# A change to a kernel

A Trainium2 kernel in raw Bass. Each change is traced through the code before it is run; then its result is given, and at the end why.

## The inputs

The reference program's inputs, by name, type and shape:

~~~text
L0_attn_x: float32 [16, 256, 128]
L0_attn_w_in: float32 [384, 128]
L0_attn_w_out: float32 [128, 128]
L0_ffn_gate_w: float32 [8, 128]
L0_ffn_wg: float32 [8, 128, 176]
L0_ffn_wu: float32 [8, 128, 176]
L0_ffn_wd: float32 [8, 176, 128]
L0_ffn_swg: float32 [128, 352]
L0_ffn_swu: float32 [128, 352]
L0_ffn_swd: float32 [352, 128]
L1_attn_Wq: float32 [128, 128]
L1_attn_bq: float32 [128]
L1_attn_Wk: float32 [128, 128]
L1_attn_bk: float32 [128]
L1_attn_Wv: float32 [128, 128]
L1_attn_bv: float32 [128]
L1_attn_Wo: float32 [128, 128]
L1_attn_bo: float32 [128]
L1_attn_rel_bias: float32 [16, 257]
L1_ffn_wqkv: float32 [2, 128, 1536]
L1_ffn_q_scale: float32 [2, 64]
L1_ffn_k_scale: float32 [2, 64]
L1_ffn_wo: float32 [2, 512, 128]
L1_ffn_ln_g: float32 [2, 128]
L1_ffn_ln_b: float32 [2, 128]
L1_ffn_w1: float32 [2, 128, 682]
L1_ffn_b1: float32 [2, 682]
L1_ffn_w2: float32 [2, 341, 128]
L1_ffn_b2: float32 [2, 128]
~~~

## The kernel

This version passes the check below. Parts that the changes do not touch are left out, as marked.

~~~python
import numpy as np
import concourse.bass as bass
from concourse import mybir
from contextlib import ExitStack
F32 = mybir.dt.float32
F32R = mybir.dt.float32r
BF16 = mybir.dt.bfloat16
I32 = mybir.dt.int32
ALU = mybir.AluOpType
ACT = mybir.ActivationFunctionType
AX = mybir.AxisListType
P = 128
NBATCH, SEQ = 16, 256
TPB = SEQ // P
NT = NBATCH * TPB
H, D = 16, 8
WIN = 64
NE, INTER, SHARED = 8, 176, 352
ROUTED = NE * INTER
FEAT = ROUTED + SHARED
FH, FD = 8, 64
INNER = FH * FD
HID = 341
# ... lines 24 to 29 left out
def window_masks():
# ... lines 31 to 34 left out
    first = valid & ((np.arange(P)[:, None] >= WIN) | (k >= WIN))
    return np.stack([first, valid], 1), delta
def shape_constants():
# ... lines 38 to 41 left out
    bias = slopes[None, :, None] * delta[:, None, :].astype(np.float32)
    l0_table = np.where(valid[:, :, None, :], bias[:, None], MASKED).astype(np.float32)
    half = np.arange(0, FD, 2, dtype=np.float32)
# ... lines 45 to 48 left out
    power = (t - SEQ // 2) / np.float32(WIN // 2)
    scale = base[None, :] ** power[:, None]
    scale = np.concatenate([scale, scale], -1).astype(np.float32)
    sign = np.where(np.arange(FD) < FD // 2, -1.0, 1.0).astype(np.float32)
    cos, sin = np.cos(freqs), np.sin(freqs) * sign
    rot = np.stack([cos * scale * 8.0, sin * scale * 8.0, cos / scale, sin / scale], 1)
    rotary = rot.reshape(TPB, P, 4, FD).transpose(1, 0, 2, 3).astype(np.float32)
    select = np.zeros((NE, ROUTED), np.float32)
    select[np.arange(ROUTED) // INTER, np.arange(ROUTED)] = 1.0
    below = (np.arange(NE)[None, :] < np.arange(NE)[:, None]).astype(np.float32)
    return {
        "c_ident": np.eye(P, dtype=np.float32),
        "c_flip": np.eye(P, dtype=np.float32)[::-1].copy(),
        "c_l0_table": l0_table,
# ... lines 63 to 69 stand in the diff
    ctx = ExitStack()
    with ctx:
        X = ctx.enter_context(nc.sbuf_tensor("X", [P, NT, P], F32))
        Y = ctx.enter_context(nc.sbuf_tensor("Y", [P, NT, P], F32))
        S = ctx.enter_context(nc.sbuf_tensor("S", [P, NT, P], F32))
        ident = ctx.enter_context(nc.sbuf_tensor("ident", [P, P], F32))
        wparts = ctx.enter_context(nc.sbuf_tensor("wparts", [P, NT, 3 * NE], F32))
        wgu = ctx.enter_context(nc.sbuf_tensor("wgu", [P, 2, FEAT], F32))
# ... lines 78 to 80 left out
        ps = ctx.enter_context(nc.psum_tensor("ps", [P, 8, 512], F32))
        skew = nc.dram_tensor("skew_scratch", (H, 512), F32, kind="Internal").ap()
        load_inputs(nc, t, X, ident, wgu, wd, sel, experts_loaded)
# ... lines 84 to 91 left out
def load_inputs(nc, t, X, ident, wgu, wd, sel, experts_loaded):
    NR, full = ROUTED // P, SHARED // P
    with nc.semaphore("x_loaded") as x_loaded, nc.Block() as block:
        @block.sync
        def _(sp):
            xv = t["L0_attn_x"].rearrange("b (t p) e -> p (b t) e", p=P)
            for q in range(4):
                sp.dma_start(X[:, 8 * q:8 * q + 8, :], xv[:, 8 * q:8 * q + 8, :]).then_inc(x_loaded, 16)
            sp.dma_start(ident[:, :], t["c_ident"]).then_inc(x_loaded, 16)
# ... lines 101 to 111 left out
def rsqrt(nc, dve, r, v, tmp):
    nc.vector.tensor_scalar(r.bitcast(I32), v.bitcast(I32), -0.5, RSQRT_MAGIC, ALU.mult, ALU.add)
    dve.drain()
    for _ in range(3):
        nc.vector.scalar_tensor_tensor(tmp, v, -0.5, r, ALU.mult, ALU.mult)
        dve.drain()
        nc.vector.tensor_tensor(tmp, tmp, r, ALU.mult)
        dve.drain()
        nc.vector.scalar_tensor_tensor(r, tmp, 1.5, r, ALU.add, ALU.mult)
        dve.drain()
# ... lines 122 to 133 left out
def layernorm(nc, name, X, Y):
    with ExitStack() as c:
# ... lines 136 to 141 left out
        def _(dve):
# ... lines 143 to 151 left out
def router(nc, t, ps, ident, Y, wparts):
    with ExitStack() as c:
# ... lines 154 to 156 left out
        xs = c.enter_context(nc.sbuf_tensor("r_xs", [P, 4, P], F32))
        xT = c.enter_context(nc.sbuf_tensor("r_xT", [P, 512], F32))
        lg = c.enter_context(nc.sbuf_tensor("r_lg", [P, NT, NE], F32))
# ... lines 160 to 165 left out
        sem = lambda n: c.enter_context(nc.semaphore("r_" + n))
        loaded, gate_T, gate_sb, staged, x_T, x_sb, logits, lg_sb, shifted, exped = map(sem, (
# ... lines 168 to 172 left out
        def _(sp):
# ... lines 174 to 178 left out
        def _(pool):
# ... lines 180 to 183 left out
        def _(pe):
# ... lines 185 to 200 left out
        def _(act):
            act.wait_ge(gate_T, 1)
            nc.scalar.activation(gwT[:, :], ps[:, 0, 0:NE], ACT.Copy).then_inc(gate_sb, 1)
            with act.Fori(0, ROUNDS) as i:
                act.wait_ge(x_T, i + 1 + START)
                act.wait_ge(logits, i + START)
                nc.scalar.activation(xT[:, :], ps[:, 1, :], ACT.Copy).then_inc(x_sb, 1)
            act.wait_ge(shifted, 1)
            nc.scalar.activation(lg[:], lg[:], ACT.Exp).then_inc(exped, 1)
        @block.vector
        def _(dve):
# ... lines 212 to 215 left out
            dve.drain()
            bc = lambda a: a[:, :].unsqueeze(2).broadcast_to([P, NT, NE])
            nc.vector.tensor_reduce(st[:, :], lg[:], AX.X, ALU.max)
            dve.drain()
            nc.vector.tensor_tensor(lg[:], lg[:], bc(st), ALU.subtract).then_inc(shifted, 1)
            dve.wait_ge(exped, 1)
            nc.vector.tensor_reduce(st[:, :], lg[:], AX.X, ALU.add)
            dve.drain()
            nc.vector.reciprocal(st[:, :], st[:, :])
            dve.drain()
            nc.vector.tensor_tensor(lg[:], lg[:], bc(st), ALU.mult)
            dve.drain()
            other = lg[:].unsqueeze(2).broadcast_to([P, NT, NE, NE])
            own = lg[:].unsqueeze(3).broadcast_to([P, NT, NE, NE])
# ... lines 230 to 232 left out
            dve.drain()
            dve.wait_ge(loaded, 32)
            nc.vector.tensor_tensor(eq[:], eq[:], lower, ALU.mult)
            dve.drain()
            nc.vector.tensor_tensor(gt[:], gt[:], eq[:], ALU.add)
            dve.drain()
            nc.vector.tensor_reduce(rank[:], gt[:], AX.X, ALU.add)
            dve.drain()
            nc.vector.tensor_scalar(rank[:], rank[:], 1.5, None, ALU.is_lt)
            dve.drain()
            nc.vector.tensor_tensor(wdense[:], lg[:], rank[:], ALU.mult)
            dve.drain()
            nc.vector.tensor_reduce(st[:, :], wdense[:], AX.X, ALU.add)
            dve.drain()
            nc.vector.tensor_scalar(st[:, :], st[:, :], 1e-20, None, ALU.add)
            dve.drain()
            nc.vector.reciprocal(st[:, :], st[:, :])
            dve.drain()
            nc.vector.tensor_tensor(wdense[:], wdense[:], bc(st), ALU.mult)
            dve.drain()
            for v in range(3):
                part = wparts[:, :, NE * v:NE * (v + 1)]
                nc.vector.tensor_copy(rounded[:], wdense[:])
                dve.drain()
                nc.vector.tensor_copy(part, rounded[:])
                dve.drain()
                if v < 2:
                    nc.vector.tensor_tensor(wdense[:], wdense[:], part, ALU.subtract)
                    dve.drain()
# ... lines 262 to 367 stand in the diff
                                 allow_slow_non_contiguous=True).then_inc(b_loaded, 16)
                for j, b in enumerate(("bv", "bo")):
                    sp.dma_start(bvo[:, j, :], t["L1_attn_" + b].unsqueeze(0).broadcast_to([P, P])).then_inc(b_loaded, 16)
                sp.wait_ge(rel_ext, 3)
                sp.dma_start(skew, ext[:, :]).then_inc(rel_out, 16)
                sp.wait_ge(rel_out, 16)
                for tile in range(TPB):
# ... lines 375 to 411 stand in the diff
            for j in range(4):
                last = nc.tensor.transpose(ps[:, 0, j * P:(j + 1) * P], wnat[:, j, :], ident[:, :])
            last.then_inc(wT_ps, 1)
# ... lines 415 to 421 stand in the diff
                    for b in range(8):
                        last = nc.tensor.matmul(ps[:, b, :], flip[:, :], rows[:, b * 512:(b + 1) * 512], start=True, stop=True)
# ... lines 424 to 529 stand in the diff
            act.wait_ge(wT_ps, 1)
            act.wait_ge(zeroed, NZERO)
            nc.scalar.activation(wT[:], ps[:, 0, :].rearrange("p (c e) -> p c e", c=4), ACT.Copy).then_inc(wT_sb, 1)
            if not windowed:
                act.wait_ge(b_loaded, NBL)
# ... lines 535 to 577 stand in the diff
                dve.wait_ge(rel_loaded, 16)
                nc.vector.tensor_copy(ext[:, 127:384], rel[:, ::-1]).then_inc(rel_ext, 1)
                nc.vector.tensor_copy(ext[:, 0:127], rel[:, 256:257].broadcast_to([H, 127])).then_inc(rel_ext, 1)
                nc.vector.tensor_copy(ext[:, 384:512], rel[:, 0:1].broadcast_to([H, 128])).then_inc(rel_ext, 1)
# ... lines 582 to 660 stand in the diff
    N = 512
    ROUNDS = NBATCH * SEQ // N
    wgu, wd, sel, loaded = weights
    HBUF = 3
    with ExitStack() as c:
        sb = lambda n, s, d=F32: c.enter_context(nc.sbuf_tensor("e_" + n, s, d))
        sem = lambda n: c.enter_context(nc.semaphore("e_" + n))
        wgu_hi, wgu_lo = sb("wgu_hi", [P, 2, FEAT], F32R), sb("wgu_lo", [P, 2, FEAT], F32R)
        wd_hi, wd_lo = sb("wd_hi", [P, NC, P], F32R), sb("wd_lo", [P, NC, P], F32R)
        sel16 = sb("sel16", [3 * NE, ROUTED], BF16)
        xs = sb("xs", [P, 4, P])
        ws = sb("ws", [P, 4, 3 * NE])
        xT = sb("xT", [P, 2, 2, N], F32R)
        wT = sb("wT", [3 * NE, 2, N], BF16)
# ... lines 675 to 679 left out
        (w_hi, w_lo, sel_sb, staged, x_T, x_hi, x_lo, w_T, w_sb, gate_ps, up_ps, route_ps, gate_sb, h1, h2, h_hi,
         h_lo, down, out_sb, out_T, x_new) = map(sem, (
# ... lines 682 to 692 left out
        def exists(i):
            return not isinstance(i, int) or 0 <= i < ROUNDS
        def after(eng, signal, count):
            if not isinstance(count, int) or count > 0:
                eng.wait_ge(signal, count)
        @block.sync
        def _(sp):
            def stage(i):
                sp.dma_start(xs[:], Y[:, bass.ds(i * 4, 4), :]).then_inc(staged, 16)
                sp.dma_start(ws[:], wparts[:, bass.ds(i * 4, 4), :]).then_inc(staged, 16)
# ... lines 703 to 707 left out
            sp.wait_ge(staged, 32 * ROUNDS)
        @block.tensor
        def _(pe):
# ... lines 711 to 766 left out
        def _(act):
# ... lines 768 to 808 left out
        def _(pool):
            def part(i, parity):
                if exists(i):
                    for b in range(NC):
                        n = CH[b][1]
                        pool.wait_ge(h_hi, i * NC + b + 1)
                        nc.gpsimd.tensor_tensor(hh[0:n, b % HBUF, 1, :], h[0:n, b % HBUF, :],
                                                hh[0:n, b % HBUF, 0, :].bitcast(F32), ALU.subtract).then_inc(h_lo, 1)
            rounds(pool, part)
        @block.vector
        def _(dve):
# ... lines 820 to 857 left out
def inner_layers(nc, t, ps, ident, Y):
    KW = 2 * WIN
    N = 512
    MLP_ROUNDS = NBATCH * SEQ // N
    TILES = NBATCH * TPB
    CH = chunks(HID)
    NC = len(CH)
    with ExitStack() as c:
        sb = lambda n, s: c.enter_context(nc.sbuf_tensor("i_" + n, s, F32))
        sem = lambda n: c.enter_context(nc.semaphore("i_" + n))
# ... lines 868 to 879 left out
        qk = sb("qk", [P, TPB, 2, FH, FD])
# ... lines 881 to 885 left out
        qT = sb("qT", [P, 4, P])
        kT = sb("kT", [P, 4, WIN + SEQ])
        V = sb("V", [P, 2, 2, TPB, INNER])
        prob = sb("prob", [P, TPB, FH, KW])
        nmax = sb("nmax", [P, TPB, FH])
        den = sb("den", [P, TPB, FH])
        probT = sb("probT", [P, 1024])
        oT = sb("oT", [P, 4, P])
# ... lines 894 to 916 left out
        NZERO = 4
        def sequences(eng, part):
            part(-1, 1)
            part(0, 0)
            with eng.Fori(0, (NBATCH - 4) // 2) as r:
                part(r * 2 + 1, 1)
                part(r * 2 + 2, 0)
            for i in range(NBATCH - 3, NBATCH + 1):
                part(i, i % 2)
        def tile_at(i, k, ahead):
            return i + (k + ahead) // TPB, (k + ahead) % TPB
        def exists(i):
            return not isinstance(i, int) or 0 <= i < NBATCH
# ... lines 930 to 938 left out
        def _(sp):
# ... lines 940 to 944 left out
            with sp.Fori(0, DEPTH) as l:
# ... lines 946 to 954 left out
                for j in range(2):
                    at = j * HID
# ... lines 957 to 978 left out
        def _(pool):
# ... lines 980 to 983 left out
            with pool.Fori(0, DEPTH) as l:
# ... lines 985 to 993 left out
                def normalise(i, k):
                    pool.wait_ge(inverted, (l * NBATCH + i) * TPB + k + 1)
                    nc.gpsimd.tensor_tensor(prob[:, k], prob[:, k],
                                            den[:, k].unsqueeze(2).broadcast_to([P, FH, KW]),
                                            ALU.mult).then_inc(normed, 1)
                def part(i, parity):
                    for k in range(TPB):
                        if exists(i + 1):
                            rotate(i + 1, k)
                        if exists(i):
                            normalise(i, k)
# ... lines 1005 to 1045 left out
                def score(i, k):
                    for h in range(FH):
                        r, u = FD * (h % 2), h // 2
                        keys = kT[r:r + FD, u].rearrange("p (b w) -> p b w", w=WIN)
                        for a in range(2):
                            if a:
                                window = keys[:, 2 * k + 1:2 * k + 3]
                            else:
                                window = keys[:, 2 * k + 1:(2 * k - 1 if k else None):-1]
                            last = nc.tensor.matmul(ps[WIN * a:WIN * (a + 1), 2 + h % 2, u * KW:(u + 1) * KW],
                                                    qT[r:r + FD, u, WIN * a:WIN * (a + 1)], window, start=True, stop=True)
                    last.then_inc(scores, 1)
# ... lines 1058 to 1065 left out
                def sums(i, k, parity):
                    m = count(i, k)
                    pe.wait_ge(zeroed, NZERO)
                    pe.wait_ge(v_sb, m + 1 + CREDIT)
                    pe.wait_ge(o_sb, m + CREDIT)
                    pe.wait_ge(pT_sb, m + 1 + CREDIT)
                    for h in range(FH):
                        slot = h % 2 * 4 + h // 2
                        for a in range(2):
                            last = nc.tensor.matmul(ps[FD * (h % 2):FD * (h % 2 + 1), 6, h // 2 * P + WIN * a:h // 2 * P + WIN * (a + 1)],
                                                    V[:, parity, 1 - a, k, FD * h:FD * (h + 1)],
                                                    probT[:, slot * P + WIN * a:slot * P + WIN * (a + 1)],
                                                    start=True, stop=True)
                    last.then_inc(pv_done, 1)
# ... lines 1080 to 1180 left out
                def exp(i, k):
                    act.wait_ge(max_done, count(i, k) + 1)
                    for h in range(FH):
                        last = nc.scalar.activation(prob[:, k, h, :], prob[:, k, h, :], ACT.Exp,
                                                    bias=nmax[:, k, h:h + 1], accum_out=den[:, k, h:h + 1])
                    last.then_inc(exped, 1)
                def keep_probT(i, k):
                    act.wait_ge(p_T, count(i, k) + 1 + CREDIT)
                    nc.scalar.activation(probT[:, :].rearrange("p (b q) -> p b q", b=2), ps[:, 4:6, :],
                                         ACT.Copy).then_inc(pT_sb, 1)
# ... lines 1191 to 1193 left out
                def part(i, parity):
                    for k in range(TPB):
                        last, ahead = tile_at(i, k, -1), tile_at(i, k, 1)
                        if exists(i + 1):
                            keep_qk(i + 1, k)
                        if exists(last[0]):
                            keep_probT(*last)
                        if exists(i):
                            exp(i, k)
                        if exists(last[0]):
                            keep_sums(*last)
                        if exists(i + 1):
                            keep_v(i + 1, k, 1 - parity)
                        if exists(ahead[0]):
                            keep_qkT(*ahead)
# ... lines 1209 to 1280 left out
                def invert(i, k):
                    dve.wait_ge(exped, count(i, k) + 1)
                    nc.vector.reciprocal(den[:, k], den[:, k]).then_inc(inverted, 1)
# ... lines 1284 to 1338 left out
        sem = lambda n: c.enter_context(nc.semaphore("f_" + n))
# ... lines 1340 to 1385 left out
~~~

## The check

Each version is built for the chip and then run in the instruction-level simulator with its race detector on. The run must end, and the outputs must be finite and agree with the reference within bounds. A version can fail by a data race, a semaphore race, a deadlock, NaN or inf, wrong values, a read of memory that it has not written, or a refusal by the build. The simulator fills memory that was never written with NaN and refuses most reads of bytes that still belong to an earlier tile.

## Change 1, to the kernel above

~~~diff
--- before.py
+++ after.py
@@ -63,7 +63,7 @@
         "c_ffn_mask": ffn_mask,
         "c_rotary": rotary,
         "c_select": np.tile(select, (3, 1)),
-        "c_heads": np.repeat(np.eye(H, dtype=np.float32), D, 0),
+        "c_quad": np.tile(np.repeat(np.eye(4, dtype=np.float32), D, 0), (4, 1)),
         "c_below": np.broadcast_to(below.reshape(1, NE * NE), (P, NE * NE)).copy(),
     }
 def build_kernel(nc, t, out):
@@ -262,106 +262,83 @@
 def head_attention(nc, name, windowed, t, ps, ident, Y, S, skew):
     KW = 2 * WIN if windowed else SEQ
     HG = 1024 // KW
-    GPT = H // HG
-    G = TPB * GPT
+    NU = H // HG
+    U = TPB * NU
+    UNITS = NBATCH * U
+    TILES = NBATCH * TPB
     PAD = WIN if windowed else 0
-    NBUF = 4
     SCALE = float(1.0 / np.sqrt(np.float32(D)))
     NVT = 2 if windowed else 1
-    HB = 512 // KW
+    KT = 1 if windowed else TPB
+    AHEAD, NBUF = 4, 5
     QG = 4
-    NQ = H // QG
+    XX = HG // 2
     with ExitStack() as c:
         sb = lambda n, s: c.enter_context(nc.sbuf_tensor(name + "_" + n, s, F32))
         sem = lambda n: c.enter_context(nc.semaphore(name + "_" + n))
         wnat = sb("wnat", [P, 4, P])
         wT = sb("wT", [P, 4, P])
-        heads = sb("heads", [P, H])
+        own = sb("own", [P, QG])
         table = sb("table", [P, TPB, H, KW])
-        xs = sb("xs", [P, TPB, P])
-        xT = sb("xT", [P, PAD + SEQ])
+        xT = sb("xT", [P, 2, PAD + SEQ])
         qT = sb("qT", [P, 2, SEQ])
         kT = sb("kT", [P, SEQ])
-        kM = sb("kM", [P, 2, H, PAD + SEQ])
-        V = sb("V", [P, 2, NVT, TPB, NQ, QG, 40])
+        kM = sb("kM", [P, 2, QG, PAD + SEQ])
+        V = sb("V", [P, 2, NVT, TPB, 4, QG, 40])
+        ones = sb("ones", [P, QG, 40])
         prob = sb("prob", [P, NBUF, HG, KW])
-        nmax = sb("nmax", [P, NBUF, HG])
-        den = sb("den", [P, NBUF, HG])
-        probT = sb("probT", [P, 2, 1024])
-        oT = sb("oT", [P, P])
+        top = sb("top", [P, NBUF, HG])
+        probT = sb("probT", [P, 4, 1024])
+        rden = sb("rden", [P, P])
+        oT = sb("oT", [P, 2, P])
         bvo = sb("bvo", [P, 2, P])
         if not windowed:
-            bqk = sb("bqk", [P, 2])
+            bqk = sb("bqk", [P, 3])
             rel = sb("rel", [H, 257])
             ext = sb("ext", [H, 512])
             flip = sb("flip", [P, P])
             rel_loaded, rel_ext, rel_out, rel_in, flipped, turned, bq_scaled = map(sem, (
                 "rel_loaded", "rel_ext", "rel_out", "rel_in", "flipped", "turned", "bq_scaled"))
-        (w_loaded, b_loaded, zeroed, wT_ps, wT_sb, staged, aux_ps, aux_free, masked, scores, biased, max_done,
-         exped, inverted, normed, p_T, pT_sb, pv_done, o_sb) = map(sem, (
-            "w_loaded", "b_loaded", "zeroed", "wT_ps", "wT_sb", "staged", "aux_ps", "aux_free", "masked", "scores",
-            "biased", "max_done", "exped", "inverted", "normed", "p_T", "pT_sb", "pv_done", "o_sb"))
+        (w_loaded, b_loaded, zeroed, wT_ps, wT_sb, aux_ps, aux_free, k_sb, masked, scores, biased, max_done,
+         shifted, exped, p_T, pT_sb, pv, o_sb) = map(sem, (
+            "w_loaded", "b_loaded", "zeroed", "wT_ps", "wT_sb", "aux_ps", "aux_free", "k_sb", "masked", "scores",
+            "biased", "max_done", "shifted", "exped", "p_T", "pT_sb", "pv", "o_sb"))
         block = c.enter_context(nc.Block())
         NWL = 64 if not windowed else 32
-        if windowed:
-            AHEAD = 2
-            FRONT = [(0, "A", "x"), (0, "B", "qk"), (1, "C", "v")]
-            MASKS = {1: (0, 1), 2: (2, 3)}
-        else:
-            AHEAD = 3
-            FRONT = [(0, "B", "x"), (1, "B", "qk"), (3, "B", "v")]
-            MASKS = {2: (0,), 3: (1,), 4: (2,), 5: (3,)}
-        JOBS = [(g, s, kind, -1, 0) for g, s, kind in FRONT]
-        for tile in range(TPB):
-            at = (tile + 1) * GPT - 1 + 2
-            JOBS.append((at % G, "C", "y", at // G, tile))
-        JOBS.sort(key=lambda j: (j[0], j[1], j[2]))
-        def has(i, job):
-            return not isinstance(i, int) or 0 <= i - job[3] < NBATCH
-        def jobs_before(i):
-            if isinstance(i, int):
-                return len(FRONT) + sum(has(j, job) for j in range(i) for job in JOBS)
-            return i * len(JOBS) + (jobs_before(1) - len(JOBS))
-        def jobs_at(i, g, slots):
-            count = 0
-            for job in JOBS:
-                if has(i, job):
-                    if job[0] == g and job[1] in slots:
-                        yield jobs_before(i) + count, job[2], i - job[3], job[4]
-                    count += 1
-        def job_of(i, kind):
-            if isinstance(i, int) and i == 0:
-                return [job[2] for job in FRONT].index(kind) + 1
-            return jobs_before(i - 1) + [job[2] for job in JOBS if has(i - 1, job)].index(kind) + 1
-        def sequences(eng, part):
-            part(0, 0)
-            with eng.Fori(0, (NBATCH - 2) // 2) as r:
-                part(r * 2 + 1, 1)
-                part(r * 2 + 2, 0)
-            part(NBATCH - 1, 1)
-            part(NBATCH, 0)
+        NBL = 32 if windowed else 16 * 6
+        NZERO = 5 + (2 if windowed else 0)
+        AT = {"x": -7, "qk": -6, "v": 0} if windowed else {"x": -8, "qk": -7, "v": -3}
+        FIRST = AT["x"]
+        LAST = UNITS + 4
+        JOBS = sorted([(i * U + AT[kind], 0, kind, i, 0) for i in range(NBATCH) for kind in AT]
+                      + [((T + 1) * NU + 3, 1, "y", T // TPB, T % TPB) for T in range(TILES)])
+        def jobs_at(step, place):
+            return [(n, kind, i, tile) for n, (s, p, kind, i, tile) in enumerate(JOBS) if (s, p) == (step, place)]
+        def job_of(kind, i, tile=0):
+            return [j[2:] for j in JOBS].index((kind, i, tile)) + 1
+        def unit(n):
+            T, u = n // NU, n % NU
+            half, pair = u % 2, u // 2
+            return T // TPB, T % TPB, pair, half
+        def head(n, b, xx):
+            _, _, pair, half = unit(n)
+            return QG * (2 * half + b) + XX * pair + xx
         def after(eng, signal, count):
-            if not isinstance(count, int) or count > 0:
+            if count > 0:
                 eng.wait_ge(signal, count)
-        def group_at(i, g, ahead):
-            at = g + ahead
-            return i + at // G, at % G, i * G + at
-        def exists(i):
-            return not isinstance(i, int) or 0 <= i < NBATCH
-        NBL = 32 if windowed else 16 * 6
         @block.sync
         def _(sp):
             if windowed:
                 wi = t["L0_attn_w_in"].rearrange("(c p) e -> p c e", p=P)
                 sp.dma_start(wnat[:, 0:3, :], wi).then_inc(w_loaded, 16)
                 sp.dma_start(wnat[:, 3, :], t["L0_attn_w_out"]).then_inc(w_loaded, 16)
-                sp.dma_start(heads[:, :], t["c_heads"]).then_inc(b_loaded, 16)
+                sp.dma_start(own[:, :], t["c_quad"]).then_inc(b_loaded, 16)
                 sp.dma_start(table[:], t["c_l0_table"]).then_inc(b_loaded, 16)
             else:
                 sp.dma_start(rel[:, :], t["L1_attn_rel_bias"]).then_inc(rel_loaded, 16)
                 for j, w in enumerate(("Wq", "Wk", "Wv", "Wo")):
                     sp.dma_start(wnat[:, j, :], t["L1_attn_" + w]).then_inc(w_loaded, 16)
-                sp.dma_start(heads[:, :], t["c_heads"]).then_inc(b_loaded, 16)
+                sp.dma_start(own[:, :], t["c_quad"]).then_inc(b_loaded, 16)
                 sp.dma_start(flip[:, :], t["c_flip"]).then_inc(b_loaded, 16)
                 for j, b in enumerate(("bq", "bk")):
                     sp.dma_start(bqk[:, j:j + 1], t["L1_attn_" + b].unsqueeze(1),
@@ -375,37 +352,38 @@
                     after(sp, flipped, tile)
                     src = bass.AP(tensor=skew.tensor, offset=skew.offset + P - P * tile,
                                   ap=[[1, P], [512, H], [1, SEQ]])
-                    sp.dma_start(prob[:].rearrange("p n a k -> p (n a) k"), src).then_inc(rel_in, 16)
-            def stage(i):
-                sp.dma_start(xs[:], Y[:, bass.ds(i * TPB, TPB), :]).then_inc(staged, 16)
-            stage(0)
-            for i in range(1, 3):
-                sp.wait_ge(aux_ps, job_of(i - 1, "x"))
-                stage(i)
-            with sp.Fori(3, NBATCH) as i:
-                sp.wait_ge(aux_ps, job_of(i - 1, "x"))
-                stage(i)
-            sp.wait_ge(staged, 16 * NBATCH)
-        NZERO = 3 if windowed else 1
+                    sp.dma_start(prob[:, 0:4].rearrange("p n a k -> p (n a) k"), src).then_inc(rel_in, 16)
+                sp.wait_ge(rel_in, 16 * TPB)
+            sp.wait_ge(w_loaded, NWL)
+            sp.wait_ge(b_loaded, NBL)
         @block.gpsimd
         def _(pool):
             nc.gpsimd.memset(V[:], 0.0).then_inc(zeroed, 1)
+            nc.gpsimd.memset(ones[:], 0.0)
+            pool.drain()
+            for x in range(QG):
+                nc.gpsimd.memset(ones[:, x, 0:D], 1.0).then_inc(zeroed, 1)
             if windowed:
-                nc.gpsimd.memset(xT[:, 0:PAD], 0.0).then_inc(zeroed, 1)
+                nc.gpsimd.memset(xT[:, :, 0:PAD], 0.0).then_inc(zeroed, 1)
                 nc.gpsimd.memset(kM[:, :, :, 0:PAD], 0.0).then_inc(zeroed, 1)
-            def normalise(n, slot):
-                pool.wait_ge(inverted, n + 1)
+            pool.wait_ge(b_loaded, NBL)
+            pool.wait_ge(zeroed, NZERO)
+            def mask_keys(i):
+                pool.wait_ge(k_sb, i + 1)
+                nc.gpsimd.tensor_tensor(kM[:, i % 2, :, PAD:PAD + SEQ], kT[:, :].unsqueeze(1).broadcast_to([P, QG, SEQ]),
+                                        own[:, :].unsqueeze(2).broadcast_to([P, QG, SEQ]), ALU.mult).then_inc(masked, 1)
+            def shift(n):
+                slot = n % NBUF
+                pool.wait_ge(max_done, n + 1)
                 s = prob[:, slot]
-                nc.gpsimd.tensor_tensor(s, s, den[:, slot].unsqueeze(2).broadcast_to([P, HG, KW]),
-                                        ALU.mult).then_inc(normed, 1)
-            def part(i, parity):
-                for g in range(G):
-                    seq, gg, n = group_at(i, g, AHEAD - 1)
-                    if exists(seq):
-                        normalise(n, gg % NBUF)
-            for g in range(AHEAD - 1):
-                normalise(g, g)
-            sequences(pool, part)
+                nc.gpsimd.tensor_tensor(s, s, top[:, slot].unsqueeze(2).broadcast_to([P, HG, KW]),
+                                        ALU.subtract).then_inc(shifted, 1)
+            mask_keys(0)
+            for n in range(UNITS):
+                i, r = divmod(n + (3 if windowed else 4), U)
+                if r == 0 and 1 <= i < NBATCH:
+                    mask_keys(i)
+                shift(n)
         @block.tensor
         def _(pe):
             pe.wait_ge(w_loaded, NWL)
@@ -415,7 +393,7 @@
             pe.wait_ge(wT_sb, 1)
             if not windowed:
                 pe.wait_ge(b_loaded, NBL)
-                rows = prob[:].rearrange("p n a k -> p (n a k)")
+                rows = prob[:, 0:4].rearrange("p n a k -> p (n a k)")
                 for tile in range(TPB):
                     pe.wait_ge(rel_in, 16 * (tile + 1))
                     after(pe, turned, tile)
@@ -424,106 +402,99 @@
                     last.then_inc(flipped, 1)
                 pe.wait_ge(turned, TPB)
             pe.wait_ge(zeroed, NZERO)
-            def job(before, kind, i, parity, tile):
-                after(pe, aux_free, before)
+            def job(n, kind, i, tile):
+                after(pe, aux_free, n)
+                par = i % 2
                 if kind == "x":
-                    pe.wait_ge(staged, 16 * (i + 1))
                     for k in range(TPB):
-                        last = nc.tensor.transpose(ps[:, 6, k * P:(k + 1) * P], xs[:, k, :], ident[:, :])
+                        last = nc.tensor.transpose(ps[:, 7, k * P:(k + 1) * P], Y[:, i * TPB + k, :], ident[:, :])
                 elif kind == "qk":
                     for j in range(2):
-                        last = nc.tensor.matmul(ps[:, 6, j * SEQ:(j + 1) * SEQ], wT[:, j, :], xT[:, PAD:PAD + SEQ],
+                        last = nc.tensor.matmul(ps[:, 7, j * SEQ:(j + 1) * SEQ], wT[:, j, :], xT[:, par, PAD:PAD + SEQ],
                                                 start=True, stop=True)
                 elif kind == "v":
                     for v in range(NVT):
                         for k in range(TPB):
                             at = PAD + P * k - WIN * v
-                            last = nc.tensor.matmul(ps[:, 6, (v * TPB + k) * P:(v * TPB + k + 1) * P],
-                                                    xT[:, at:at + P], wT[:, 2, :], start=True, stop=True)
+                            last = nc.tensor.matmul(ps[:, 7, (v * TPB + k) * P:(v * TPB + k + 1) * P],
+                                                    xT[:, par, at:at + P], wT[:, 2, :], start=True, stop=True)
                 else:
-                    pe.wait_ge(o_sb, i * TPB + tile + 1)
-                    last = nc.tensor.matmul(ps[:, 6, 0:P], oT[:, :], wT[:, 3, :], start=True, stop=True)
+                    T = i * TPB + tile
+                    pe.wait_ge(o_sb, T + 1)
+                    last = nc.tensor.matmul(ps[:, 7, 0:P], oT[:, T % 2, :], wT[:, 3, :], start=True, stop=True)
                 last.then_inc(aux_ps, 1)
-            def score(i, g, n, parity, banks):
-                tile, h0 = g // GPT, (g % GPT) * HG
-                if 0 in banks:
-                    after(pe, biased, n - 1)
-                    after(pe, masked, i * NQ + (h0 + HG) // QG)
-                for b in banks:
-                    h, bank = h0 + b * HB, 2 * (g % 2) + b
+            def score(n):
+                i, tile, pair, half = unit(n)
+                after(pe, biased, n - 1)
+                pe.wait_ge(masked, i + 1)
+                pe.wait_ge(aux_free, job_of("qk", i))
+                par = i % 2
+                for b in range(2):
+                    g = 32 * (2 * half + b)
+                    bank = 2 * (n % 2) + b
                     if windowed:
-                        for half in range(2):
-                            at = WIN * (2 * tile + half)
-                            last = nc.tensor.matmul(ps[WIN * half:WIN * (half + 1), bank, :], qT[:, parity, at:at + WIN],
-                                                    kM[:, parity, h:h + HB, at:at + KW], start=True, stop=True)
+                        for w in range(2):
+                            at = WIN * (2 * tile + w)
+                            last = nc.tensor.matmul(ps[WIN * w:WIN * (w + 1), bank, :], qT[g:g + 32, par, at:at + WIN],
+                                                    kM[g:g + 32, par, :, at:at + KW], start=True, stop=True,
+                                                    tile_position=(g, WIN * w))
                     else:
-                        last = nc.tensor.matmul(ps[:, bank, :], qT[:, parity, P * tile:P * (tile + 1)],
-                                                kM[:, parity, h:h + HB, :], start=True, stop=True)
-                if 1 in banks:
-                    last.then_inc(scores, 1)
-            def transposes(g, n):
+                        last = nc.tensor.matmul(ps[:, bank, :], qT[g:g + 32, par, P * tile:P * (tile + 1)],
+                                                kM[g:g + 32, par, XX * pair:XX * (pair + 1), :], start=True, stop=True,
+                                                tile_position=(g, 0))
+                last.then_inc(scores, 1)
+            def transposes(n):
                 after(pe, pT_sb, n)
-                pe.wait_ge(normed, n + 1)
-                flat = prob[:, g % NBUF].rearrange("p a k -> p (a k)")
+                pe.wait_ge(exped, n + 1)
+                flat = prob[:, n % NBUF].rearrange("p a k -> p (a k)")
                 for b in range(8):
                     last = nc.tensor.transpose(ps[:, 4 + b // 4, (b % 4) * P:(b % 4 + 1) * P],
                                                flat[:, b * P:(b + 1) * P], ident[:, :])
                 last.then_inc(p_T, 1)
-            def values(parity, v, k, h):
-                group = V[:, parity, v, k, h // QG].rearrange("p x d -> p (x d)")
-                return group[:, 32 * (h % QG):32 * (h % QG) + 32]
-            def sums(i, g, n, parity):
-                tile, h0 = g // GPT, (g % GPT) * HG
-                if g % GPT == 0:
+            def sums(m, part):
+                i, tile, pair, _ = unit(2 * m)
+                par = i % 2
+                if pair == 0 and part == 0:
                     after(pe, o_sb, i * TPB + tile)
-                if g == 0:
-                    pe.wait_ge(aux_free, job_of(i, "v"))
-                pe.wait_ge(pT_sb, n + 1)
-                for q in range(HG // QG):
-                    rows = slice(32 * (h0 // QG + q), 32 * (h0 // QG + q + 1))
-                    if windowed:
-                        for half in range(2):
-                            for x in range(QG):
-                                a = q * QG + x
-                                last = nc.tensor.matmul(ps[rows, 7, WIN * half:WIN * (half + 1)],
-                                                        values(parity, 1 - half, tile, h0 + a),
-                                                        probT[:, g % 2, a * P + WIN * half:a * P + WIN * (half + 1)],
-                                                        start=(x == 0), stop=(x == QG - 1))
-                    else:
-                        for x in range(QG):
-                            for k in range(TPB):
-                                b = (q * QG + x) * TPB + k
-                                last = nc.tensor.matmul(ps[rows, 7, 0:P], values(parity, 0, k, h0 + q * QG + x),
-                                                        probT[:, g % 2, b * P:(b + 1) * P],
-                                                        start=(x == 0 and k == 0), stop=(x == QG - 1 and k == TPB - 1))
-                if g % GPT == GPT - 1:
-                    last.then_inc(pv_done, 1)
-            def part(i, parity):
-                for g in range(G):
-                    def small(slots):
-                        for before, kind, seq, tile in jobs_at(i, g, slots):
-                            job(before, kind, seq, parity ^ (kind != "y"), tile)
-                    seq, gg, n = group_at(i, g, AHEAD)
-                    par = parity ^ (g + AHEAD >= G)
-                    small("A")
-                    if exists(seq):
-                        score(seq, gg, n, par, (0,))
-                    small("B")
-                    if exists(seq):
-                        score(seq, gg, n, par, (1,))
-                    small("C")
-                    if exists(i):
-                        transposes(g, i * G + g)
-                    small("D")
-                    seq, gg, n = group_at(i, g, -1)
-                    if exists(seq):
-                        sums(seq, gg, n, parity ^ (g == 0))
-                    small("E")
-            for before, (_, _, kind) in enumerate(FRONT):
-                job(before, kind, 0, 0, 0)
-            for g in range(AHEAD):
-                score(0, g, g, 0, (0, 1))
-            sequences(pe, part)
+                    pe.wait_ge(aux_free, job_of("v", i))
+                pe.wait_ge(pT_sb, 2 * m + 2)
+                for xx in range(part * XX // 2, (part + 1) * XX // 2):
+                    x = XX * pair + xx
+                    first, final = x == 0, x == QG - 1
+                    for k in range(KT):
+                        for w in range(2 if windowed else 1):
+                            for g in range(4):
+                                src = probT[:, (2 * m + g // 2) % 4]
+                                at = (((g % 2) * XX + xx) * KT + k) * P
+                                if windowed:
+                                    vals = V[:, par, 1 - w, tile, g].rearrange("p x d -> p (x d)")
+                                    cols = slice(WIN * w, WIN * (w + 1))
+                                else:
+                                    vals = V[:, par, 0, k, g].rearrange("p x d -> p (x d)")
+                                    cols = slice(0, P)
+                                nc.tensor.matmul(ps[32 * g:32 * g + 32, 6, cols], vals[:, 32 * x:32 * x + 32],
+                                                 src[:, at + cols.start:at + cols.stop],
+                                                 start=(first and k == 0 and cols.start == 0), stop=False,
+                                                 tile_position=(0, 32 * g))
+                        for g in range(4):
+                            src = probT[:, (2 * m + g // 2) % 4]
+                            at = (((g % 2) * XX + xx) * KT + k) * P
+                            last = nc.tensor.matmul(ps[32 * g:32 * g + 32, 6, P:2 * P],
+                                                    ones[:].rearrange("p x d -> p (x d)")[:, 32 * x:32 * x + 32],
+                                                    src[:, at:at + P], start=False, stop=(final and k == KT - 1),
+                                                    tile_position=(0, 32 * g))
+                last.then_inc(pv, 1)
+            for step in range(FIRST, LAST):
+                for n, kind, i, tile in jobs_at(step, 0):
+                    job(n, kind, i, tile)
+                if 0 <= step + AHEAD < UNITS:
+                    score(step + AHEAD)
+                if 0 <= step < UNITS:
+                    transposes(step)
+                if 0 <= step - 2 < UNITS:
+                    sums((step - 2) // 2, step % 2)
+                for n, kind, i, tile in jobs_at(step, 1):
+                    job(n, kind, i, tile)
         @block.scalar
         def _(act):
             nc.scalar.preload_act_table(ACT.Exp)
@@ -535,43 +506,51 @@
                 for tile in range(TPB):
                     act.wait_ge(flipped, tile + 1)
                     nc.scalar.activation(table[:, tile], ps[:].rearrange("p b (a k) -> p (b a) k", k=KW), ACT.Copy).then_inc(turned, 1)
-            def job(before, kind, parity):
+                act.wait_ge(bq_scaled, 1)
+            def job(n, kind, i, tile):
+                act.wait_ge(aux_ps, n + 1)
+                par = i % 2
                 if kind == "x":
-                    act.wait_ge(aux_ps, before + 1)
-                    nc.scalar.activation(xT[:, PAD:PAD + SEQ], ps[:, 6, 0:SEQ], ACT.Copy).then_inc(aux_free, 1)
-            def exp(n, slot):
-                act.wait_ge(max_done, n + 1)
-                for a in range(HG):
-                    last = nc.scalar.activation(prob[:, slot, a, :], prob[:, slot, a, :], ACT.Exp,
-                                                bias=nmax[:, slot, a:a + 1], accum_out=den[:, slot, a:a + 1])
-                last.then_inc(exped, 1)
-            def copy_sums(count):
-                act.wait_ge(pv_done, count)
-                nc.scalar.activation(oT[:, :], ps[:, 7, 0:P], ACT.Copy).then_inc(o_sb, 1)
-            def part(i, parity):
-                for g in range(G):
-                    seq, gg, _ = group_at(i, g, -2)
-                    if gg % GPT == GPT - 1 and exists(seq):
-                        copy_sums(seq * TPB + gg // GPT + 1)
-                    for before, kind, _, _ in jobs_at(i, g, "A"):
-                        job(before, kind, parity ^ (kind != "y"))
-                    seq, gg, n = group_at(i, g, AHEAD - 1)
-                    if exists(seq):
-                        exp(n, gg % NBUF)
-                    for before, kind, _, _ in jobs_at(i, g, "BC"):
-                        job(before, kind, parity ^ (kind != "y"))
-                    if exists(i):
-                        n = i * G + g
-                        act.wait_ge(p_T, n + 1)
-                        nc.scalar.activation(probT[:, g % 2, :].rearrange("p (b n) -> p b n", b=2), ps[:, 4:6, :],
-                                             ACT.Copy).then_inc(pT_sb, 1)
-                    for before, kind, _, _ in jobs_at(i, g, "DE"):
-                        job(before, kind, parity ^ (kind != "y"))
-            for before, (_, _, kind) in enumerate(FRONT):
-                job(before, kind, 0)
-            for g in range(AHEAD - 1):
-                exp(g, g)
-            sequences(act, part)
+                    nc.scalar.activation(xT[:, par, PAD:PAD + SEQ], ps[:, 7, 0:SEQ], ACT.Copy).then_inc(aux_free, 1)
+                elif kind == "qk":
+                    after(act, masked, i)
+                    q, k = ps[:, 7, 0:SEQ], ps[:, 7, SEQ:2 * SEQ]
+                    if windowed:
+                        nc.scalar.activation(kT[:, :], k, ACT.Copy).then_inc(k_sb, 1)
+                        nc.scalar.activation(qT[:, par, :], q, ACT.Copy, scale=SCALE).then_inc(aux_free, 1)
+                    else:
+                        nc.scalar.activation(kT[:, :], k, ACT.Identity, bias=bqk[:, 1:2]).then_inc(k_sb, 1)
+                        nc.scalar.activation(qT[:, par, :], q, ACT.Identity, bias=bqk[:, 2:3], scale=SCALE).then_inc(aux_free, 1)
+                elif kind == "v":
+                    if windowed:
+                        for v in range(NVT):
+                            for k in range(TPB):
+                                src = ps[:, 7, (v * TPB + k) * P:(v * TPB + k + 1) * P]
+                                last = nc.scalar.activation(V[:, par, v, k, :, :, 0:D],
+                                                            src.rearrange("p (g x d) -> p g x d", g=4, x=QG), ACT.Copy)
+                        last.then_inc(aux_free, 1)
+                else:
+                    nc.scalar.activation(S[:, i * TPB + tile, :], ps[:, 7, 0:P], ACT.Copy).then_inc(aux_free, 1)
+            def exp(n):
+                act.wait_ge(shifted, n + 1)
+                s = prob[:, n % NBUF].rearrange("p a k -> p (a k)")
+                nc.scalar.activation(s, s, ACT.Exp).then_inc(exped, 1)
+            def keep_probT(n):
+                act.wait_ge(p_T, n + 1)
+                after(act, pv, 2 * ((n - 4) // 2) + 2)
+                nc.scalar.activation(probT[:, n % 4].rearrange("p (b n) -> p b n", b=2), ps[:, 4:6, :],
+                                     ACT.Copy).then_inc(pT_sb, 1)
+            for step in range(FIRST, LAST):
+                for n, kind, i, tile in jobs_at(step, 0):
+                    if windowed or kind != "v":
+                        job(n, kind, i, tile)
+                if 0 <= step + 1 < UNITS:
+                    exp(step + 1)
+                if 0 <= step < UNITS:
+                    keep_probT(step)
+                if windowed:
+                    for n, kind, i, tile in jobs_at(step, 1):
+                        job(n, kind, i, tile)
         @block.vector
         def _(dve):
             if not windowed:
@@ -582,79 +561,53 @@
             dve.wait_ge(b_loaded, NBL)
             dve.wait_ge(zeroed, NZERO)
             if not windowed:
+                nc.vector.tensor_scalar_mul(bqk[:, 2:3], bqk[:, 0:1], SCALE).then_inc(bq_scaled, 1)
                 dve.wait_ge(turned, TPB)
-            def job(before, kind, i, parity, tile):
-                if kind == "x":
-                    return
-                dve.wait_ge(aux_ps, before + 1)
-                if kind == "qk":
-                    q, k = ps[:, 6, 0:SEQ], ps[:, 6, SEQ:2 * SEQ]
-                    if windowed:
-                        nc.vector.tensor_scalar_mul(qT[:, parity, :], q, SCALE)
-                        last = nc.vector.tensor_copy(kT[:, :], k)
-                    else:
-                        nc.vector.tensor_scalar(qT[:, parity, :], q, bqk[:, 0:1], SCALE, ALU.add, ALU.mult)
-                        last = nc.vector.tensor_scalar(kT[:, :], k, bqk[:, 1:2], None, ALU.add)
-                elif kind == "v":
-                    for v in range(NVT):
-                        for k in range(TPB):
-                            split = lambda a: a.rearrange("p (g x d) -> p g x d", g=NQ, x=QG)
-                            src = split(ps[:, 6, (v * TPB + k) * P:(v * TPB + k + 1) * P])
-                            dst = V[:, parity, v, k, :, :, 0:D]
-                            if windowed:
-                                last = nc.vector.tensor_copy(dst, src)
-                            else:
-                                last = nc.vector.tensor_tensor(dst, src, split(bvo[:, 0, :]), ALU.add)
-                else:
-                    dst = S[:, bass.ds(i * TPB + tile, 1), :]
-                    src = ps[:, 6, 0:P].unsqueeze(1)
-                    if windowed:
-                        last = nc.vector.tensor_copy(dst, src)
-                    else:
-                        last = nc.vector.tensor_tensor(dst, src, bvo[:, 1:2, :], ALU.add)
-                last.then_inc(aux_free, 1)
-            def mask_keys(parity, quarters):
-                for r in quarters:
-                    own = heads[:, QG * r:QG * (r + 1)].unsqueeze(2).broadcast_to([P, QG, SEQ])
-                    nc.vector.tensor_tensor(kM[:, parity, QG * r:QG * (r + 1), PAD:PAD + SEQ],
-                                            kT[:, :].unsqueeze(1).broadcast_to([P, QG, SEQ]), own,
-                                            ALU.mult).then_inc(masked, 1)
-            def bias_max(g, n):
-                tile, h0, slot = g // GPT, (g % GPT) * HG, g % NBUF
+            def add_bias(n, slot):
+                i, tile, pair, half = unit(n)
                 dve.wait_ge(scores, n + 1)
-                s = prob[:, slot]
-                nc.vector.tensor_tensor(s.rearrange("p (b a) k -> p b (a k)", b=2),
-                                        ps[:, 2 * (g % 2):2 * (g % 2) + 2, :],
-                                        table[:, tile, h0:h0 + HG, :].rearrange("p (b a) k -> p b (a k)", b=2),
+                after(dve, p_T, n - NBUF + 1)
+                heads = table[:, tile].rearrange("p (g x) k -> p g x k", x=QG)
+                nc.vector.tensor_tensor(prob[:, slot].rearrange("p (b x) k -> p b x k", b=2),
+                                        ps[:, 2 * (n % 2):2 * (n % 2) + 2, :].rearrange("p b (x k) -> p b x k", k=KW),
+                                        heads[:, 2 * half:2 * half + 2, XX * pair:XX * (pair + 1), :],
                                         ALU.add).then_inc(biased, 1)
+            def row_max(n, slot):
+                nc.vector.tensor_reduce(top[:, slot], prob[:, slot], AX.X, ALU.max).then_inc(max_done, 1)
+            def normalise(T):
+                dve.wait_ge(pv, (T + 1) * NU)
+                after(dve, aux_ps, job_of("y", (T - 2) // TPB, T % 2) if T >= 2 else 0)
+                nc.vector.reciprocal(rden[:, :], ps[:, 6, P:2 * P])
                 dve.drain()
-                nc.vector.tensor_reduce(nmax[:, slot], s, AX.X, ALU.max, negate=True).then_inc(max_done, 1)
-            def invert(n, slot):
-                dve.wait_ge(exped, n + 1)
-                nc.vector.reciprocal(den[:, slot], den[:, slot]).then_inc(inverted, 1)
-            def part(i, parity):
-                for g in range(G):
-                    for before, kind, at, tile in jobs_at(i, g, "AB"):
-                        job(before, kind, at, parity ^ (kind != "y"), tile)
-                    if exists(i + 1) and g in MASKS:
-                        mask_keys(1 - parity, MASKS[g])
-                    seq, gg, n = group_at(i, g, AHEAD)
-                    if exists(seq):
-                        bias_max(gg, n)
-                    seq, gg, n = group_at(i, g, AHEAD - 1)
-                    if exists(seq):
-                        invert(n, gg % NBUF)
-                    for before, kind, at, tile in jobs_at(i, g, "CDE"):
-                        job(before, kind, at, parity ^ (kind != "y"), tile)
-            for before, (_, _, kind) in enumerate(FRONT):
-                job(before, kind, 0, 0, 0)
-            dve.drain()
-            mask_keys(0, range(NQ))
-            for g in range(AHEAD):
-                bias_max(g, g)
-            for g in range(AHEAD - 1):
-                invert(g, g)
-            sequences(dve, part)
+                nc.vector.tensor_tensor(oT[:, T % 2, :], ps[:, 6, 0:P], rden[:, :], ALU.mult).then_inc(o_sb, 1)
+                dve.drain()
+            def job(n, kind, i, tile):
+                dve.wait_ge(aux_ps, n + 1)
+                if kind == "v":
+                    for k in range(TPB):
+                        split = lambda a: a.rearrange("p (g x d) -> p g x d", g=4, x=QG)
+                        last = nc.vector.tensor_tensor(V[:, i % 2, 0, k, :, :, 0:D], split(ps[:, 7, k * P:(k + 1) * P]),
+                                                       split(bvo[:, 0, :]), ALU.add)
+                    last.then_inc(aux_free, 1)
+                elif kind == "y":
+                    nc.vector.tensor_tensor(S[:, i * TPB + tile, :], ps[:, 7, 0:P], bvo[:, 1, :], ALU.add).then_inc(aux_free, 1)
+            for step in range(FIRST, LAST):
+                T, r = divmod(step - 1, NU)
+                if r == 0 and 1 <= T <= TILES:
+                    normalise(T - 1)
+                n = step + AHEAD
+                if 0 <= n < UNITS:
+                    add_bias(n, n % NBUF)
+                if not windowed:
+                    for a, kind, i, tile in jobs_at(step - 1, 1) + jobs_at(step, 0):
+                        if kind in ("v", "y"):
+                            job(a, kind, i, tile)
+                dve.drain()
+                if 0 <= n < UNITS:
+                    row_max(n, n % NBUF)
+            if not windowed:
+                for a, kind, i, tile in jobs_at(LAST - 1, 1):
+                    job(a, kind, i, tile)
 def experts(nc, t, ps, ident, X, Y, S, wparts, weights):
     CH = chunks(FEAT)
     NC, NR = len(CH), ROUTED // P
~~~

### Trace

1. The diff, hunk by hunk.
 - Constants: `c_heads` becomes `c_quad`, shape [128, 4].
 - Setup: `G`/`GPT` give way to `NU`, `U`, `UNITS`, `TILES`. `NBUF` is 5 and `AHEAD` 4. `xs`, `nmax`, `den` go. `own`, `ones`, `top`, `rden` arrive. `xT`, `oT` double, `probT` has 4 slots, `kM` shrinks to 4 columns of heads. Semaphores `k_sb`, `shifted`, `pv` are new. `JOBS` is one sorted list.
 - sync: `stage` is removed, waits are added at the end.
 - gpsimd: `ones`, `mask_keys`, `shift`.
 - tensor: jobs move to bank 7, scores use 32-row tiles on banks 0-3, sums use bank 6, and everything is unrolled over `step`.
 - scalar: evicts x and qk, plus windowed v and y; runs `exp`, `keep_probT`.
 - vector: `add_bias`, `row_max`, `normalise`, and the non-windowed v and y.

2. Constants and `ones`. `c_quad` repeats eye(4) eight times (32x4) and tiles it by 4 to 128x4, which fits `own` [P, QG]. `ones` has 1.0 at flat 40x..40x+7. Slice 32x..32x+31 places it at 8x, and for x=3 the slice 96..127 holds only 120..127. The row layout 8x+d matches `V`. `pool.drain()` separates the zeroing from the ones.

3. Scores. Does one bank receive two row tiles at once? Unit n uses bank 2*(n%2)+b and row group 32*(2*half+b), with half = n%2 because NU is even. Bank 0 only sees row group 0, bank 1 group 32, bank 2 group 64, bank 3 group 96. The Trainium skill restricts different row tiles in one bank; here each bank has one. Rewriting a bank waits `biased` at n-1, so `add_bias(n-2)` has read it.

4. Sums in bank 6. `start` is true only for x=0, k=0, columns from 0, once per quadrant g. By the Trainium skill's PSUM page that clears the bank's bits for that quadrant, so columns 64.. and 128..255 overwrite first and accumulate later. `sums(m, 0)` of a new tile waits `o_sb` at T, after `normalise(T-1)` has read. `normalise(T)` waits `pv` at (T+1)*NU: two increments for each of NU/2 pairs gives NU per tile. The counts agree.

5. Reuse of doubled buffers. Windowed (U=4): `V[par]` for sequence i is written after PE's v job at step 4i; the last sums of i-2 are PE step 4(i-1)+1 = 4i-3, earlier in PE order. `kM[par]` follows `k_sb`, which follows the qk job at 4i-6; the last score of i-2 is step 4(i-1)-5 = 4i-9. `xT`: x at 4i-7 follows v of i-2 at 4i-8. `kT` rewriting waits `masked` at i. `prob` slot n%5 waits `p_T` at n-4, so transpose n-5 has read it. These close.

6. Windowed schedule. Jobs form a serial chain: each waits `after(pe, aux_free, n)`. ScalarE handles all. At step 5: x(3), then `exp(6)`, `keep_probT(5)`, then y(0). PE at step 6 wants qk(3), needing y(0) evicted; ScalarE reaches that after `exp(6)`, whose row maximum is VectorE step 2, and after `keep_probT(5)`, which needs `pv` at 2 from PE step 3. All earlier, so the first layer proceeds.

7. Non-windowed schedule. KW=256, HG=4, NU=4, U=8. `AT` is x -8, qk -7, v -3; y sits at 4(T+1)+3, place 1. The sorted list begins x0 (-8), qk0 (-7), v0 (-3), x1 (0), qk1 (1), v1 (5), y for T=0 (7, place 1), x2 (8, place 0). Indices run 0 to 7, so x2 has n=7.

8. First trips on VectorE. Step -3: `add_bias(1)` needs `score(1)`, issued by PE in step -3 after the v0 job. That score does not wait for v0's eviction, so VectorE passes and then evicts v0. Step 5 with v1 behaves alike: `score(9)` follows the v1 matmuls and waits only `biased`, `masked` and the qk job. These pass.

9. Can step 8 pass? PE runs `jobs_at(8, 0)` first, which is x2. It issues `after(pe, aux_free, 7)`, so it needs seven increments: six from x0, qk0, v0, x1, qk1, v1, and the seventh from y of T=0, whose matmul PE issued at the end of step 7.

10. Who gives the seventh? ScalarE handles `jobs_at(step, 1)` only under `if windowed:`, so here it is VectorE, through `jobs_at(step - 1, 1) + jobs_at(step, 0)`. Step-7 y is therefore taken in VectorE's step 8. In that step VectorE first runs `add_bias(12, ...)`, since n = 8 + AHEAD = 12, beginning with `dve.wait_ge(scores, 13)`.

11. Who gives the thirteenth `scores`? `score(12)`, called by PE when step + 4 = 12, in step 8, textually after the x2 job. PE waits for `aux_free` 7 before it can issue `score(12)`; VectorE waits for `scores` 13 before it can reach the y eviction that raises `aux_free` to 7. Each queue issues in program order, and no other engine increments `scores`; ScalarE's later `aux_free` increment for x2 needs x2's own `aux_ps`. The cycle closes.

12. Is it an off-by-one in reading? `normalise` at VectorE step 8 has divmod(7, 4) remainder 3, so nothing intervenes. At step 7 VectorE takes `jobs_at(6, 1)`, which is empty. The other y phase, step 11, is evicted in VectorE step 12, where PE's `jobs_at(12, 0)` is empty (v is at 13), so only y with even T meets the x job of the very next step. That happens first at step 8 and depends on no timing.

13. Remaining places. `bqk[:, 2:3]` is written by VectorE before ScalarE's `bq_scaled` wait. `normalise` takes one PSUM tensor per instruction. Lines invoking the non-windowed form are left out, but its `L1_attn_` weights are loaded there.

14. Weighing: the windowed layer's accesses appear ordered, while the non-windowed layer should stop in step 8 on every schedule, with PE at `aux_free` 7 and VectorE at `scores` 13. The forecast is a deadlock.

Verdict before the run: it deadlocks (chance of passing: 4 in 100).

### Result

The version deadlocked.

~~~text
DeadlockException: Deadlock detected!
simulate(): machine quiescent with 23 timeline(s) still parked — deadlock:
  core 0 I-11937: parked on SemWait { wait: SyncWait { sync_type: semaphore, id: 163, ant_name: Some("a1_aux_ps"), wait_mode: sem_ge_imm, wait_value: Some(8), wait_reg: None }, receive_overhead_ns: 8 }
  core 0 I-12699: parked on SemWait { wait: SyncWait { sync_type: semaphore, id: 167, ant_name: Some("a1_scores"), wait_mode: sem_ge_imm, wait_value: Some(13), wait_reg: None }, receive_overhead_ns: 11 }
  core 0 I-13589: parked on SemWait { wait: SyncWait { sync_type: semaphore, id: 97, ant_name: Some("barrier_Pool_Activation_PE_DVE_SP_release"), wait_mode: sem_ge_imm, wait_value: Some(1), wait_reg: None }, receive_overhead_ns: 0 }
  core 0 I-7191: parked on SemWait { wait: SyncWait { sync_type: semaphore, id: 165, ant_name: Some("a1_k_sb"), wait_mode: sem_ge_imm, wait_value: Some(3), wait_reg: None }, receive_overhead_ns: 35 }
[cut]
~~~

## Trying a fix

Steps 9 to 11 found it: `a1_scores` 13 is VectorE before unit 12, and `a1_aux_ps` 8 is ScalarE at x2. The TensorE line, `aux_free` 7, is likely in the cut part. VectorE must evict the previous step's y before `add_bias`.

~~~diff
--- before.py
+++ after.py
@@ -597,10 +597,10 @@
                     normalise(T - 1)
                 n = step + AHEAD
-                if 0 <= n < UNITS:
-                    add_bias(n, n % NBUF)
                 if not windowed:
                     for a, kind, i, tile in jobs_at(step - 1, 1) + jobs_at(step, 0):
                         if kind in ("v", "y"):
                             job(a, kind, i, tile)
+                if 0 <= n < UNITS:
+                    add_bias(n, n % NBUF)
                 dve.drain()
                 if 0 <= n < UNITS:
~~~

At step 8 the y eviction now needs only TensorE's step 7 and raises `aux_free` to 7, so x2 and then `score(12)` can issue. A v eviction needs only its own matmuls, which precede that step's score. The drain still separates `add_bias` from `row_max`, and no count or buffer changes. The remaining risk is a second fault in the second layer or after it that the deadlock hid; the traced reuses there appear ordered. Chance of passing: 88 in 100.

The patched version passed the check.

The run confirms that the y eviction may precede `add_bias` and that the deadlock hid no other fault the check finds; it was not run on a chip. The patch cures the cycle. Only y had to move: v, from `jobs_at(step, 0)`, moved too, so in such a step `add_bias`, and with it `biased`, comes after that eviction. The change is kept, and no other printed place shows the slip.

## Why change 1 failed

When two engines wait on each other's queues, an eviction that frees a shared bank must not stand behind a wait for work that the producer issues after needing that bank. The rule follows from the order of the waits in each engine's program.

Before the change, the slots kept to it: TensorE issued both score parts before a y job in slot "C", and VectorE ran `bias_max` and then that eviction in the same step.

The Trainium skill's PSUM page gives VectorE a strict FIFO and has matmuls start in program order, and its page on debugging hangs lists unsatisfiable waits as a cause, so a chip should hang too (not run).

The trace in hindsight. The forecast of a deadlock was right, by the true cause; steps 9 to 11 decided it and hold. The pass of the patched version agrees with them, since it changes only the place of the evictions in VectorE's loop. The failing run bears out step 8: VectorE stopped only at `scores` 13, so it had passed the waits in front of both earlier v evictions. Step 6 is borne out, as the patch leaves the windowed order unchanged and the check passed. Step 13 rested on left-out lines for which call is the non-windowed one; the prefix `a1_` agrees with `L1_attn_`. The buffer reuse in the second, non-windowed layer was not settled by the failing run; the patched version ran to the end with the race detector on and no race was reported.

To carry over. When one shared bank's evictions are reordered among engines, take each job's free signal and check that the evicting engine reaches it before any wait on work the producer issues after that signal, especially where an end-of-step job meets a start-of-step job.
